# A change to a kernel

A Trainium2 kernel in raw Bass. Each change is traced through the code before it is run; then its result is given, and at the end why.

## The inputs

From the reference program:

~~~python
kernel_name = 'mk_xattn_ffn_d2_seqx_r8_d7d098'
~~~

The reference program's inputs, by name, type and shape:

~~~text
x: float32 [8, 128, 512]
ctx_4096: float32 [8, 128, 512]
mask_1x1xSxS2_ff0: float32 [1, 1, 128, 128]
mask_BxSxS2_bk0: bool [8, 128, 128]
L0_xattn_Wq: float32 [4096, 512]
L0_xattn_Wk: float32 [1024, 512]
L0_xattn_Wv: float32 [1024, 512]
L0_xattn_Wo: float32 [512, 4096]
L0_xattn_q_norm_w: float32 [128]
L0_xattn_k_norm_w: float32 [128]
L0_ffn_A_w: float32 [512, 512]
L0_ffn_B_w: float32 [512, 512]
L0_ffn_Wq_w: float32 [16, 512]
L0_ffn_keys: float32 [64, 16]
L1_xattn_position_bias: float32 [32, 128, 128]
L1_xattn_ln_weight: float32 [512]
L1_xattn_w_q: float32 [4096, 512]
L1_xattn_w_k: float32 [4096, 512]
L1_xattn_w_v: float32 [4096, 512]
L1_xattn_w_out: float32 [512, 4096]
L1_ffn_w1: int32 [5504, 64]
L1_ffn_s1: float32 [11008]
L1_ffn_w2: int32 [5504, 64]
L1_ffn_s2: float32 [11008]
L1_ffn_w3: int32 [5504, 64]
L1_ffn_s3: float32 [11008]
~~~

## The kernel

This version passes the check below. Parts that the changes do not touch are left out, as marked.

~~~python
from contextlib import ExitStack
import concourse.bass as bass
from concourse import mybir
F32 = mybir.dt.float32
F32R = mybir.dt.float32r
I32 = mybir.dt.int32
U8 = mybir.dt.uint8
ALU = mybir.AluOpType
ACT = mybir.ActivationFunctionType
AX = mybir.AxisListType
P = 128
D = 512
KT = D // P
NB = 8
TOK = NB * P
HALF = TOK // 2
H = 32
KVH = 8
GH = H // KVH
GROUPS = H // GH
# ... lines 21 to 27 left out
class Chunks:
    def __init__(self, before, pattern, times=1):
        self.pattern, self.times = pattern, times
        self.c0, self.p0, self.d0 = (before.c1, before.p1, before.d1) if before else (0, 0, 0)
# ... lines 32 to 39 left out
    def high(self, t, i):
        return t * self.n + (self.c0 + i + 1)
    def low(self, t, i):
        kind = self.pattern[i]
        done = self.pattern[: i + 1].count(kind)
        if kind == "P":
            return "P", t * self.np + (self.p0 + done)
        return "D", t * self.nd + (self.d0 + done)
# ... lines 48 to 50 left out
):
    kv_c = Chunks(None, "DPDPDPDP" "DPDP" "PPPPPPPPPPPP")
    q0_c = Chunks(kv_c, "PDPD")
    l0_c = Chunks(q0_c, "PPDDDPPP", GROUPS - 1)
    l0e_c = Chunks(l0_c, "PDDD")
    F0_R, F0_A, F0_Y, F0_B, F0_K, F0_V, F0_X, F0_Q, F0_Q1, F0_K1, F0_N = 0, 1, 5, 9, 13, 14, 18, 22, 23, 24, 25
    f0_c = Chunks(l0e_c, "P" * F0_N)
    l1_c = Chunks(f0_c, "PPPP" * GH, GROUPS - 1)
    l1e_c = Chunks(l1_c, "PPP" "PPP" "P" "P")
    L1E = {(0, "o"): 0, (0, "q"): 1, (0, "k"): 2, (1, "o"): 3, (1, "q"): 4, (1, "k"): 5, (2, "o"): 6, (3, "o"): 7}
    with ExitStack() as top:
        def alloc(stack, name, shape, dt=F32):
            return stack.enter_context(nc.sbuf_tensor(name, shape, dt))
# ... lines 64 to 89 left out
        sc0 = alloc(top, "sc0", [P, 8, GH])
        with ExitStack() as s:
            v0 = alloc(s, "v0", [P, NB, KVH * P])
            k_t = alloc(s, "k_t", [P, KVH * TOK])
            w_o0 = alloc(s, "w_o0", [P, 2, GH, D], F32R)
            with ExitStack() as s2:
                kv_w1 = alloc(s2, "kv_w1", [P, 2, KT, D], F32R)
                k_raw = alloc(s2, "k_raw", [P, 4, D])
                k_sq = alloc(s2, "k_sq", [P, D])
            with ExitStack() as s2:
                q_raw = alloc(s2, "q_raw", [P, 2, D])
                q_sq = alloc(s2, "q_sq", [P, D])
# ... lines 102 to 110 stand in the diff
            w_v1 = alloc(s, "w_v1", [P, 2, KT, D], F32R)
            w_o1 = alloc(s, "w_o1", [P, 2, 2, D], F32R)
            k_t1 = alloc(s, "k_t1", [P, 2, TOK])
            v1 = alloc(s, "v1", [P, NB, D])
            with ExitStack() as s2:
                z = alloc(s2, "z", [P, NB, D])
                z_t = alloc(s2, "z_t", [P, 2, 2, D], F32R)
                qr = alloc(s2, "qr", [RD, TOK])
                scr = alloc(s2, "scr", [P, NB, NE])
                top1 = alloc(s2, "top1", [P, NB, 8])
# ... lines 121 to 128 left out
            with ExitStack() as s2:
# ... lines 130 to 134 left out
                o_t1 = alloc(s2, "o_t1", [P, 2, 2, TOK], F32R)
# ... lines 136 to 150 left out
        bank = top.enter_context(nc.psum_tensor("bank", [P, 8, 512], F32))
        raw_loaded = [sem(f"raw_loaded{i}") for i in range(RAW)]
        w_high, w_low_p, w_low_d = sem("w_high"), sem("w_low_pool"), sem("w_low_vector")
        x_loaded, small_loaded, keys_loaded, lnw_loaded = sem("x_loaded"), sem("small_loaded"), sem("keys_loaded"), sem("lnw_loaded")
        ones_set, ident_set, qk_w_set, mask_set = sem("ones_set"), sem("ident_set"), sem("qk_w_set"), sem("mask_set")
        kv_mm, kv_out, k_squared, k_sum, k_eps, k_rstd, k_hat, kt_mm, kt_out = (
            sem(n) for n in ("kv_mm", "kv_out", "k_squared", "k_sum", "k_eps", "k_rstd", "k_hat", "kt_mm", "kt_out"))
# ... lines 158 to 167 stand in the diff
                "r_mm", "r_out", "sc_mm", "sc_out", "t1", "rep1", "t2", "rep2", "sel", "sub", "exp", "gated", "sum", "inv",
                "gate", "z_mm", "z_out", "z_gated", "zt_mm", "zt_high", "zt_low", "mm", "added"))
        (q1_mm, k1_mm, q1_out, k1_out, v1_mm, v1_out, s1_mm, s1_biased, s1_masked, s1_max, s1_floor, p1_exp, p1_guard, p1_inv, p1_norm, pt1_mm, pt1_out,
         pv1_mm, ot1_high, ot1_low, o1_mm, x1_added) = (
            sem("a1_" + n) for n in (
                "q_mm", "k_mm", "q_out", "k_out", "v_mm", "v_out", "s_mm", "s_biased", "s_masked", "s_max", "s_floor", "p_exp", "p_guard", "p_inv", "p_norm",
                "pt_mm", "pt_out", "pv_mm", "ot_high", "ot_low", "o_mm", "x_added"))
        bias_loaded = [sem(f"bias_loaded{i}") for i in range(2)]
        pk_loaded = [sem(f"packed_loaded{i}") for i in range(3)]
        unpacked, scaled, f1_high, f1_low, ab_mm, silu_done, h_done, h_high, h_low, f1_mm, f1_added = (
            sem("f1_" + n) for n in ("unpacked", "scaled", "high", "low", "ab_mm", "silu", "h", "h_high", "h_low", "mm", "added"))
        stored = sem("stored")
        block = top.enter_context(nc.Block())
        def wait_low(eng, chunks, t, i):
            kind, n = chunks.low(t, i)
            eng.wait_ge(w_low_p if kind == "P" else w_low_d, n)
        def wait_lows(eng, chunks, t, first, last):
            for kind in "PD":
                own = [i for i in range(first, last + 1) if chunks.pattern[i] == kind]
                if own:
                    wait_low(eng, chunks, t, own[-1])
        def load(sp, chunks, t, i, src):
# ... lines 190 to 194 left out
            else:
                before, tb, ib = owner(chunks, t, r)
                wait_low(sp, before, tb, ib)
            sp.dma_start(raw[:, chunks.slot(i), :], src).then_inc(raw_loaded[chunks.slot(i)], 16)
        order = [kv_c, q0_c, l0_c, l0e_c, f0_c, l1_c, l1e_c]
        def owner(chunks, t, r):
# ... lines 201 to 208 left out
            at = b.n * b.times + r
            return b, at // b.n, at % b.n
        def high(act, chunks, t, i, dst):
            act.wait_ge(raw_loaded[chunks.slot(i)], chunks.loaded(t, i))
            act.activation(dst, raw[:, chunks.slot(i), :], ACT.Copy).then_inc(w_high, 1)
        def low(eng, chunks, t, i, dst, dst_high):
            eng.wait_ge(w_high, chunks.high(t, i))
            eng.tensor_tensor(dst, raw[:, chunks.slot(i), :], dst_high.bitcast(F32), ALU.subtract).then_inc(
                w_low_p if chunks.pattern[i] == "P" else w_low_d, 1)
        def product(pe, dst, terms, first=True, final=True, before=None):
            n = len(terms)
            for k, ((lh, ll), (rh, rl)) in enumerate(terms):
                if before:
                    before(k)
                pe.matmul(dst, lh, rh, start=(first and k == 0), stop=False)
                pe.matmul(dst, lh, rl, start=False, stop=False)
                last = pe.matmul(dst, ll, rh, start=False, stop=(final and k == n - 1))
            return last
        def xn_tile(b):
            return [(xn_t[:, 0, kt, b * P:(b + 1) * P], xn_t[:, 1, kt, b * P:(b + 1) * P]) for kt in range(KT)]
        def xn_half(f):
            return [(xn_t[:, 0, kt, f * HALF:(f + 1) * HALF], xn_t[:, 1, kt, f * HALF:(f + 1) * HALF]) for kt in range(KT)]
        def ctx_tile(b):
            return [(wide[:, 0, kt, b * P:(b + 1) * P], wide[:, 1, kt, b * P:(b + 1) * P]) for kt in range(KT)]
        def heads4(ap):
            return ap.rearrange("p (h n) -> p h n", h=GH)
        def over(ap, n):
            return ap.unsqueeze(2).broadcast_to([P, ap.shape[1], n])
        def repeat(ap, n):
            return ap.unsqueeze(1).broadcast_to([P, n, ap.shape[1]])
        def transposes(pe, dst, src):
# ... lines 240 to 246 stand in the diff
            dve.wait_ge(L["stats"], b + 1)
            dve.bn_aggr(mv[:, b, :], st[:, b, :]).then_inc(L["aggr"], 1)
            if b % 4 == 3:
                dve.wait_ge(L["aggr"], b + 1)
                dve.tensor_scalar(ve[:, b - 3:b + 1], mv[:, b - 3:b + 1, 1], EPS, None, ALU.add).then_inc(L["eps"], 1)
        def ln_rstd(pool, i, f):
            L = ln_sems[i]
            pool.wait_ge(L["eps"], f + 1)
            pool.tensor_tensor(rs[:, 4 * f:4 * f + 4], ve[:, 4 * f:4 * f + 4], minus_half[:, 0:4], ALU.pow).then_inc(L["rstd"], 1)
        def ln_nmr(dve, i, f):
            L = ln_sems[i]
            dve.wait_ge(L["rstd"], f + 1)
            dve.scalar_tensor_tensor(nmr[:, 4 * f:4 * f + 4], mv[:, 4 * f:4 * f + 4, 0], -1.0, rs[:, 4 * f:4 * f + 4],
                                     ALU.mult, ALU.mult).then_inc(L["nmr"], 1)
        def ln_apply(act, i, b):
            L = ln_sems[i]
            act.wait_ge(L["nmr"], b // 4 + 1)
            if b >= 2:
                act.wait_ge(L["tr"], b - 1)
            act.activation(xn[:, b % 2, :], x[:, b, :], ACT.Identity, bias=nmr[:, b:b + 1], scale=rs[:, b:b + 1]).then_inc(L["xn"], 1)
        def ln_transpose(pe, i, b, src=None, ready=None):
            L = ln_sems[i]
            pe.wait_ge(ready or L["xn"], b + 1)
            if b >= 2:
                pe.wait_ge(L["low"], b - 1)
            transposes(pe, LN_BANKS[i][b % 2], (src or xn)[:, b % 2, :]).then_inc(L["tr"], 1)
        def ln_high(act, i, b):
            L = ln_sems[i]
            act.wait_ge(L["tr"], b + 1)
            act.activation(xn_t[:, 0, :, b * P:(b + 1) * P], heads4(bank[:, LN_BANKS[i][b % 2], :]), ACT.Copy).then_inc(L["high"], 1)
        def ln_low(dve, i, b):
            L = ln_sems[i]
            dve.wait_ge(L["high"], b + 1)
            dve.tensor_tensor(xn_t[:, 1, :, b * P:(b + 1) * P], heads4(bank[:, LN_BANKS[i][b % 2], :]),
                              xn_t[:, 0, :, b * P:(b + 1) * P].bitcast(F32), ALU.subtract).then_inc(L["low"], 1)
        def kv_slot(m, part, kt):
            return (w_o0 if m % 2 == 0 else kv_w1)[:, part, kt, :]
# ... lines 284 to 286 left out
            return ("ctx", 1, i - 8) if i < 12 else ("w", 1 + (i - 12) // 4, i % 4)
        def kv_dst(i, part):
            what, m, kt = kv_what(i)
            return wide[:, part, kt, m * HALF:(m + 1) * HALF] if what == "ctx" else kv_slot(m, part, kt)
# ... lines 291 to 296 stand in the diff
            if i == 20:
                eng.wait_ge(kv_mm, 16)
        def wq_slot(par, part, kt):
            if isinstance(par, int):
                return wide[:, part, kt, par * D:(par + 1) * D]
            return wide[:, part, kt, bass.ds(par * D, D)]
        L0_ITEMS = [("q", 0, 0), ("o", 0, 1), ("o", 1, 1), ("o", 2, 2), ("o", 3, 2), ("q", 1, 3), ("q", 2, 4), ("q", 3, 5)]
        def l0_items(g, b, last):
            if last:
                return [(l0e_c, 0, k, "o", k) for k, bb in enumerate((1, 1, 2, 2)) if bb == b]
            return [(l0_c, g, k, what, piece) for k, (what, piece, bb) in enumerate(L0_ITEMS) if bb == b]
        def l0_dst(g, what, piece, part):
# ... lines 309 to 314 stand in the diff
                else:
                    eng.wait_ge(o_mm, 8 * g)
        def f0_dst(i, part):
            if i == F0_R:
# ... lines 319 to 329 left out
            w, head = {F0_K: (w_k1, 0), F0_Q: (w_q1, 0), F0_Q1: (w_q1, 1), F0_K1: (w_k1, 1)}[i]
# ... lines 331 to 378 left out
        def l1_free(eng, g, j, what):
            if what == "q":
                eng.wait_ge(k1_mm, 8 * g + 2 * j + 2)
            if what == "o" and not (isinstance(g, int) and g == 0 and j < 2):
                eng.wait_ge(o1_mm, 16 * g + 8 * (j // 2))
            if what == "v" and j == 0:
                eng.wait_ge(v1_mm, 8 * g + 8)
# ... lines 386 to 390 left out
        def tiles(eng, body):
            for t in range(3):
                body(t, t % 2)
            with eng.Fori(1, (HT - 3) // 2) as i:
                body(i * 2 + 1, 1)
                body(i * 2 + 2, 0)
            for t in range(HT - 2, HT + 1):
                body(t, t % 2)
        @block.sync
# ... lines 400 to 406 stand in the diff
                load(sp, q0_c, 0, i, l0_q[0, i])
            def group(g, first, last):
                for b in range(NB):
                    for chunks, t, i, what, piece in l0_items(g, b, last):
                        if what == "o":
                            h = GH * g + piece
                            src = l0_o[h] if isinstance(h, int) else l0_o[bass.ds(h, 1)].rearrange("a p n -> (a p) n")
                        else:
                            src = l0_q[g + 1, piece] if isinstance(g, int) else l0_q[bass.ds(g + 1, 1), piece].rearrange("a p n -> (a p) n")
                        load(sp, chunks, t, i, src)
            groups(sp, group)
            for i in range(f0_c.n):
                load(sp, f0_c, 0, i, f0_src(i))
                if i == F0_K:
                    sp.wait_ge(o_mm, 64)
                    sp.dma_start(lnw[:, :], ln_w.partition_broadcast(P)).then_inc(lnw_loaded, 16)
            sp.wait_ge(ln_sems[2]["tr"], NB)
            for h in range(2):
                sp.dma_start(b_sb[:, h, :], bias[h]).then_inc(bias_loaded[h], 16)
            def group1(g, first, last):
                for j in range(GH):
                    for chunks, t, i, what in l1_items(g, j, last):
                        load(sp, chunks, t, i, l1_src(g, j, what))
                    if not (last and j >= 2):
                        n = 4 * g + j
                        src = bias[n + 2] if isinstance(n, int) else bias[bass.ds(n + 2, 1)].rearrange("a p n -> (a p) n")
                        sp.wait_ge(s1_biased, 2 * n + 2)
                        sp.dma_start(b_sb[:, j % 2, :], src).then_inc(bias_loaded[j % 2], 16)
# ... lines 435 to 437 left out
            def packed(t, first=False):
                for k, (p, s_) in enumerate(((f1_p1, f1_s1), (f1_p3, f1_s3), (f1_p2, f1_s2))):
                    if not first:
                        sp.wait_ge(scaled, 3 * (t - 1) + k + 1)
                    for dst, src in ((pk, p), (ps, s_)):
                        at = src[t] if isinstance(t, int) else src[bass.ds(t, 1)].rearrange("a p n -> (a p) n")
                        sp.dma_start(dst[:, k, :], at).then_inc(pk_loaded[k], 16)
# ... lines 445 to 452 left out
        def _(pool):
            pool.memset(minus_half[:, :], -0.5).then_inc(ones_set, 1)
            pool.memset(ident[:, :], 0.0).then_inc(ident_set, 1)
            pool.wait_ge(ident_set, 1)
# ... lines 457 to 475 stand in the diff
            def square(s, b):
                pool.wait_ge(q_out, s + 1)
                if not (isinstance(s, int) and s == 0):
                    pool.wait_ge(q_sum, s)
                pool.tensor_tensor(q_sq[:, :], q_raw[:, b % 2, :], q_raw[:, b % 2, :], ALU.mult).then_inc(q_squared, 1)
            def normalise(s, b):
                pool.wait_ge(q_eps, s + 1)
                if not (isinstance(s, int) and s == 0):
                    pool.wait_ge(q_hat, s)
                pool.tensor_tensor(sc0[:, 4, :], sc0[:, 3, :], minus_half[:, 0:GH], ALU.pow).then_inc(q_rstd, 1)
                pool.wait_ge(q_rstd, s + 1)
                q = heads4(q_raw[:, b % 2, :])
                pool.tensor_tensor(q, q, over(sc0[:, 4, :], P), ALU.mult).then_inc(q_hat, 1)
# ... lines 489 to 515 left out
            def residual(f):
                for b in range(4 * f, 4 * f + 4):
                    pool.wait_ge(ln_sems[2]["xn"], b + 1)
                    pool.tensor_tensor(x[:, b, :], x[:, b, :], xn[:, b % 2, :], ALU.add).then_inc(ln2_res, 1)
# ... lines 520 to 532 left out
            def low1(t, par, k, dst):
                pool.wait_ge(f1_high, 3 * t + k + 1)
                pool.tensor_tensor(dst[:, par, 1, :], dq[:, k, :], dst[:, par, 0, :].bitcast(F32), ALU.subtract).then_inc(f1_low, 1)
# ... lines 536 to 540 left out
            def tile(t, par):
                if isinstance(t, int) and t + 1 >= HT:
                    return
                for k, w in enumerate((w_g, w_u, w_d)):
                    low1(t + 1, 1 - par, k, w)
            tiles(pool, tile)
        @block.scalar
        def _(act):
            for dst, src in ((m0[:, :], mask0), (qn_w[:, :], q_norm), (kn_w[:, :], k_norm), (m1u[:, :, :], mask1), (shl[:, :], shift_l),
                             (shr[:, :], shift_r), (keys[:, :], f0_keys)):
                act.dma_start(dst, src).then_inc(small_loaded, 16)
            def kv_high(i):
                kv_free(act, i)
# ... lines 554 to 563 stand in the diff
                    if i >= 4:
                        act.wait_ge(kt_mm, i - 3)
                    act.activation(k_raw[:, i % 4, :], bank[:, i % 2, :], ACT.Copy)
                    if i >= 1:
# ... lines 568 to 594 stand in the diff
                    act.wait_ge(o_mm, s - 1)
                act.activation(o_t0[:, b % 2, 0, :], bank[:, 5, :], ACT.Copy).then_inc(ot_high, 1)
            def high0(i):
                f0_free(act, i)
                high(act, f0_c, 0, i, f0_dst(i, 0))
            def w_highs(g, b, items):
                for chunks, t, i, what, piece in items:
                    l0_free(act, g, b, what, piece)
                    high(act, chunks, t, i, l0_dst(g, what, piece, 0))
            def group(g, first, last):
                for b in range(NB):
                    s = NB * g + b
                    head = first and b == 0
# ... lines 608 to 612 left out
                    act.wait_ge(s_max, s + 1)
                    if not head:
                        act.wait_ge(pt_mm, s)
                    for h in range(GH):
                        e = act.activation(p0[:, h, :], sm0[:, h, :], ACT.Exp, bias=sc0[:, 5, h:h + 1], accum_out=sc0[:, 6, h:h + 1])
                    e.then_inc(p_exp, 1)
# ... lines 619 to 730 left out
            def group1(g, first, last):
                for j in range(GH):
                    n = 4 * g + j
                    head0 = first and j == 0
                    end = last and j == GH - 1
                    items = l1_items(g, j, last)
                    def item(k):
                        if k < len(items):
                            chunks, t, i, what = items[k]
# ... lines 740 to 811 left out
            def tile(t, par):
                first = isinstance(t, int) and t == 0
                end = t if isinstance(t, int) else 0
# ... lines 815 to 824 left out
        def _(dve):
# ... lines 826 to 833 left out
            for i in range(20):
                if i < 16:
                    dve.wait_ge(kv_out, i + 1)
                    if i >= 1:
                        dve.wait_ge(k_eps, i)
                    dve.tensor_reduce(sc0[:, 0, :], heads4(k_sq[:, :]), AX.X, ALU.add).then_inc(k_sum, 1)
# ... lines 840 to 842 left out
                    dve.tensor_scalar(sc0[:, 1, :], sc0[:, 0, :], EPS * P, None, ALU.add).then_inc(k_eps, 1)
# ... lines 844 to 847 left out
                    dve.tensor_tensor(kr, kr, over(sc0[:, 2, :], P), ALU.mult).then_inc(k_hat, 1)
                if 3 <= i < 19:
                    k = i - 3
                    m, b = k // 8, k % 8
# ... lines 852 to 862 stand in the diff
                lows(q0_c, 0, c, lambda q: wq_slot(0, q, c))
            def q_sums(s):
                dve.wait_ge(q_squared, s + 1)
                if not (isinstance(s, int) and s == 0):
                    dve.wait_ge(q_eps, s)
                dve.tensor_reduce(sc0[:, 7, :], heads4(q_sq[:, :]), AX.X, ALU.add).then_inc(q_sum, 1)
                dve.wait_ge(q_sum, s + 1)
                if not (isinstance(s, int) and s == 0):
                    dve.wait_ge(q_rstd, s)
                dve.tensor_scalar(sc0[:, 3, :], sc0[:, 7, :], EPS * P, None, ALU.add).then_inc(q_eps, 1)
            def qt_evac(s):
                dve.wait_ge(qt_mm, s + 1)
                if not (isinstance(s, int) and s == 0):
                    dve.wait_ge(s_mm, s)
                dve.tensor_copy(q_t[:, :], bank[:, 2, :]).then_inc(qt_out, 1)
# ... lines 878 to 886 stand in the diff
            def w_lows(g, b, last):
                for chunks, t, i, what, piece in l0_items(g, b, last):
                    if chunks.pattern[i] == "D":
                        low(dve, chunks, t, i, l0_dst(g, what, piece, 1), l0_dst(g, what, piece, 0))
            def group(g, first, last):
                for b in range(NB):
                    s = NB * g + b
                    head = first and b == 0
                    dve.wait_ge(s_mm, s + 1)
                    if not head:
                        dve.wait_ge(p_exp, s)
                    dve.tensor_tensor(sm0[:, :, :], heads4(bank[:, 4, :]), repeat(m0[:, :], GH), ALU.add).then_inc(s_masked, 1)
                    dve.wait_ge(s_masked, s + 1)
                    dve.tensor_reduce(sc0[:, 5, :], sm0[:, :, :], AX.X, ALU.max, negate=True).then_inc(s_max, 1)
# ... lines 901 to 907 stand in the diff
                        if not (first and b == 3):
                            dve.wait_ge(x_added, s - 3)
                        add_x(s - 3, b - 3)
                        if last and b >= 3:
                            dve.wait_ge(x_added, s - 2)
                            ln_stats(dve, 1, b - 3)
                    dve.wait_ge(p_exp, s + 1)
                    if not head:
                        dve.wait_ge(p_norm, s)
                    dve.reciprocal(sc0[:, 0, :], sc0[:, 6, :]).then_inc(p_inv, 1)
                    dve.wait_ge(p_inv, s + 1)
                    dve.tensor_tensor(p0[:, :, :], p0[:, :, :], over(sc0[:, 0, :], P), ALU.mult).then_inc(p_norm, 1)
                    if not (last and b == 7):
                        qt_evac(s + 1)
                    if not head:
# ... lines 923 to 925 left out
                    if b != 2:
                        w_lows(g, b, last)
                    if last and b == 6:
# ... lines 929 to 934 stand in the diff
                add_x(s - NB + b, b)
                dve.wait_ge(x_added, s - NB + b + 1)
                ln_stats(dve, 1, b)
# ... lines 938 to 943 left out
            ln_nmr(dve, 1, 1)
# ... lines 945 to 954 left out
            dve.tensor_tensor(gate[:, :, :], scr[:, :, :], top1[:, :, 0:1].broadcast_to([P, NB, NE]), ALU.subtract).then_inc(sub_done, 1)
# ... lines 956 to 967 left out
            dve.tensor_reduce(gsum[:, :], gate[:, :, :], AX.X, ALU.add).then_inc(g_sum, 1)
# ... lines 969 to 1042 left out
            def group1(g, first, last):
                for j in range(GH):
                    n = 4 * g + j
                    head0 = first and j == 0
                    par = j % 2
                    for f in range(2):
                        k = 2 * n + f
                        dve.wait_ge(s1_mm, k + 1)
                        if f == 0:
                            dve.wait_ge(bias_loaded[par], 16 * ((GH // 2) * g + j // 2 + 1))
                        if not head0:
                            dve.wait_ge(p1_exp, k - 1)
                        dve.tensor_tensor(sm1[:, f], bank[:, 2 + f, :].rearrange("p (b n) -> p b n", b=4), repeat(b_sb[:, par, :], 4),
                                          ALU.add).then_inc(s1_biased, 1)
                        dve.wait_ge(s1_biased, k + 1)
                        dve.tensor_tensor(sm1[:, f], sm1[:, f], m1[:, 4 * f:4 * f + 4, :], ALU.add).then_inc(s1_masked, 1)
# ... lines 1059 to 1070 left out
                    for f in range(2):
# ... lines 1072 to 1075 left out
                        dve.tensor_tensor(o_t1[:, par, 1, f * HALF:(f + 1) * HALF], bank[:, 5, :],
                                          o_t1[:, par, 0, f * HALF:(f + 1) * HALF].bitcast(F32), ALU.subtract).then_inc(ot1_low, 1)
                    for b in range(NB if j % 2 else 0):
                        u = 16 * g + 8 * (j // 2) + b
                        dve.wait_ge(o1_mm, u + 1)
                        if not (first and j == 1):
# ... lines 1082 to 1088 stand in the diff
                            if b == 5:
                                ln_nmr(dve, 3, 0)
            groups(dve, group1)
            for b in range(4):
                ln_low(dve, 3, b)
                if b == 0:
                    ln_nmr(dve, 3, 1)
# ... lines 1096 to 1101 left out
            def tile(t, par):
                first = isinstance(t, int) and t == 0
                end = t if isinstance(t, int) else 1
                for f in range(2):
                    if end < HT:
# ... lines 1107 to 1111 left out
                        dve.tensor_tensor(h_t[:, par, 1, f * HALF:(f + 1) * HALF], hf[:, f, :],
                                          h_t[:, par, 0, f * HALF:(f + 1) * HALF].bitcast(F32), ALU.subtract).then_inc(h_low, 1)
                    for b in range(4 * f, 4 * f + 4) if not first else ():
                        dve.wait_ge(f1_mm, NB * t - NB + b + 1)
                        if not (isinstance(t, int) and t == 1):
                            dve.wait_ge(f1_added, NB * t - 2 * NB + b + 1)
                        dve.tensor_tensor(x[:, b, :], bank[:, 4 + b % 4, :], x[:, b, :], ALU.add).then_inc(f1_added, 1)
                    if end + 2 < HT:
                        for k in range(3):
                            (scale if f else unpack)(t + 2, k)
            tiles(dve, tile)
# ... lines 1123 to 1128 stand in the diff
                if i == 0:
                    before = lambda kt: wait_lows(pe, kv_c, 0, 2 * kt, 2 * kt + 1)
                elif i == 4:
                    before = lambda kt: wait_lows(pe, kv_c, 0, 8 + kt, 8 + kt)
                elif b == 0:
# ... lines 1134 to 1140 stand in the diff
                    pe.wait_ge(k_hat, k + 1)
# ... lines 1142 to 1175 stand in the diff
                    pe.wait_ge(x_added, s)
                product(pe, bank[:, 1, :], [((o_t0[:, b % 2, 0, h * P:(h + 1) * P], o_t0[:, b % 2, 1, h * P:(h + 1) * P]),
                                             (w_o0[:, 0, h, :], w_o0[:, 1, h, :])) for h in range(GH)], before=before).then_inc(o_mm, 1)
            def group(g, first, last):
                for b in range(NB):
                    s = NB * g + b
                    head = first and b == 0
                    pe.wait_ge(qt_out, s + 1)
                    if not head:
                        pe.wait_ge(s_masked, s)
                    at = g * TOK + b * P
# ... lines 1187 to 1192 left out
                    if not (last and b >= 6):
                        if b < 6:
                            q_mms(s + 2, b + 2, g % 2, None)
                        else:
                            need = (lambda kt: wait_lows(pe, l0_c, g, 4 + kt if kt else 0, 4 + kt if kt else 0)) if b == 6 else None
# ... lines 1198 to 1219 left out
            def router(f):
                pe.wait_ge(ln_sems[1]["low"], 4 * f + 4)
# ... lines 1222 to 1225 left out
                terms = [((w_r[:, 0, kt * P:(kt + 1) * P], w_r[:, 1, kt * P:(kt + 1) * P]), r) for kt, r in enumerate(xn_half(f))]
# ... lines 1227 to 1278 left out
            for b in range(NB):
# ... lines 1280 to 1284 left out
                terms = [((z_t[:, b % 2, 0, kt * P:(kt + 1) * P], z_t[:, b % 2, 1, kt * P:(kt + 1) * P]),
# ... lines 1286 to 1289 left out
            def qk(n, j, k, pieces=range(KT)):
# ... lines 1291 to 1313 left out
            wait_lows(pe, f0_c, 0, F0_X, F0_X + 3)
# ... lines 1315 to 1322 left out
            wait_lows(pe, f0_c, 0, F0_Q, F0_Q)
            pe.wait_ge(ln_sems[2]["low"], 4)
# ... lines 1325 to 1328 left out
            pe.wait_ge(ln_sems[2]["low"], NB)
            qk(0, 0, 1)
            def group1(g, first, last):
                for j in range(GH):
                    n = 4 * g + j
                    head0 = first and j == 0
                    end = last and j == GH - 1
                    for f in range(2):
                        pe.wait_ge(q1_out, 2 * n + f + 1)
                        pe.wait_ge(k1_out, 2 * n + f + 1)
                        if not head0:
                            pe.wait_ge(s1_biased, 2 * n - 1 + f)
                        elif f == 0:
                            pe.wait_ge(ln_sems[2]["low"], NB)
                        for b in range(4):
                            at = (4 * f + b) * P
                            mm = pe.matmul(bank[:, 2 + f, b * P:(b + 1) * P], q_t1[:, j % 2, at:at + P], k_t1[:, j % 2, at:at + P],
# ... lines 1346 to 1362 stand in the diff
                            pe.wait_ge(pt1_out, 2 * n + f)
                        transposes(pe, 4, p1[:, f].rearrange("p b n -> p (b n)")).then_inc(pt1_mm, 1)
                        if not end:
                            if f == 0:
# ... lines 1367 to 1372 stand in the diff
                        if j == 0 and f == 0:
                            pe.wait_ge(v1_out, 8 * g + 8)
                        for b in range(4):
# ... lines 1376 to 1378 left out
                    if j % 2:
                        if last:
                            wait_lows(pe, l1e_c, 0, L1E[(j, "o")], L1E[(j, "o")])
                        else:
                            wait_lows(pe, l1_c, g, 4 * j, 4 * j)
# ... lines 1384 to 1390 stand in the diff
                        terms = [((o_t1[:, h, 0, b * P:(b + 1) * P], o_t1[:, h, 1, b * P:(b + 1) * P]), (w_o1[:, h, 0, :], w_o1[:, h, 1, :]))
                                 for h in range(2)]
                        product(pe, bank[:, 6 + b % 2, :], terms).then_inc(o1_mm, 1)
                    if j == GH - 1 and not last:
                        wait_lows(pe, l1_c, g, 15, 15)
# ... lines 1396 to 1398 left out
            for b in range(4):
                ln_transpose(pe, 3, b)
            def gate_up(t, par, f):
# ... lines 1402 to 1404 left out
                if first:
                    pe.wait_ge(ln_sems[3]["low"], 4 * f + 4)
                for k, w in enumerate((w_g, w_u)):
                    if not first:
                        pe.wait_ge(h_done, 2 * t + f - 1)
                    terms = [((w[:, par, 0, kt * P:(kt + 1) * P], w[:, par, 1, kt * P:(kt + 1) * P]), r) for kt, r in enumerate(xn_half(f))]
                    product(pe, bank[:, 2 * f + k, :], terms).then_inc(ab_mm, 1)
            def down(t, par, b, reused=True):
# ... lines 1413 to 1415 left out
                product(pe, bank[:, 4 + b % 4, :], [((h_t[:, par, 0, b * P:(b + 1) * P], h_t[:, par, 1, b * P:(b + 1) * P]),
                                                     (w_d[:, par, 0, :], w_d[:, par, 1, :]))]).then_inc(f1_mm, 1)
            def tile(t, par):
                first = isinstance(t, int) and t == 0
                end = t if isinstance(t, int) else 1
# ... lines 1421 to 1482 left out
~~~

## The check

Each version is built for the chip and then run in the instruction-level simulator with its race detector on. The run must end, and the outputs must be finite and agree with the reference within bounds. A version can fail by a data race, a semaphore race, a deadlock, NaN or inf, wrong values, a read of memory that it has not written, or a refusal by the build. The simulator fills memory that was never written with NaN and refuses most reads of bytes that still belong to an earlier tile. The race detector takes semaphore waits and drains, with what follows from them, as order. Queue order serves between TensorE's matmuls and transposes, except in the row-tile case below; on another engine it does not order a compute instruction's write after an earlier compute instruction's read, whatever the distance. It also counts as data races, when nothing orders them, two engines on one PSUM bank and 32-partition quadrant, reads included; two matmuls from different row tiles of one tiling mode into one bank and quadrant; and two Pool instructions in which different Q7 cores both read or both write the same 16 partitions, the cores being counted from each operand's start partition. A wait on an engine's compute instruction covers its earlier compute instructions. Most reads of SBUF or PSUM bytes last written under another tensor's name are refused, padding included.

## Change 1, to the kernel above

~~~diff
--- before.py
+++ after.py
@@ -102,9 +102,9 @@
                 q_t = alloc(s2, "q_t", [P, D])
                 sm0 = alloc(s2, "sm0", [P, GH, P])
                 p0 = alloc(s2, "p0", [P, GH, P])
-                p_t0 = alloc(s2, "p_t0", [P, D])
+                p_t0 = alloc(s2, "p_t0", [P, 2, D], F32R)
                 o_t0 = alloc(s2, "o_t0", [P, 2, 2, D], F32R)
-                v_st = alloc(s2, "v_st", [P, 2, P])
+                v_st = alloc(s2, "v_st", [P, 2, 2, P], F32R)
         with ExitStack() as s:
             w_q1 = alloc(s, "w_q1", [P, 2, 2, D], F32R)
             w_k1 = alloc(s, "w_k1", [P, 2, 2, D], F32R)
@@ -158,10 +158,10 @@
         ln_sems = [{n: sem(f"ln{i}_{n}") for n in ("stats", "aggr", "eps", "rstd", "nmr", "xn", "tr", "high", "low")} for i in range(4)]
         ln2_ss, ln2_eps, ln2_rr, ln2_res, ln2_w = (sem("ln2_" + n) for n in ("ss", "e2", "rr", "res", "w"))
         (q_mm, q_out, q_squared, q_sum, q_eps, q_rstd, q_hat, qt_mm, qt_out, s_mm, s_masked, s_max, p_exp, p_inv, p_norm,
-         pt_mm, pt_out, v_staged, pv_mm, ot_high, ot_low, o_mm, x_added) = (
+         pt_mm, pt_out, pt_low, v_high, v_staged, pv_mm, ot_high, ot_low, o_mm, x_added) = (
             sem("a0_" + n) for n in (
                 "q_mm", "q_out", "q_squared", "q_sum", "q_eps", "q_rstd", "q_hat", "qt_mm", "qt_out", "s_mm", "s_masked",
-                "s_max", "p_exp", "p_inv", "p_norm", "pt_mm", "pt_out", "v_staged", "pv_mm", "ot_high", "ot_low", "o_mm", "x_added"))
+                "s_max", "p_exp", "p_inv", "p_norm", "pt_mm", "pt_out", "pt_low", "v_high", "v_staged", "pv_mm", "ot_high", "ot_low", "o_mm", "x_added"))
         (r_mm, r_out, sc_mm, sc_out, t1_done, rep1_done, t2_done, rep2_done, sel_done, sub_done, exp_done, gated, g_sum, g_inv,
          g_done, z_mm, z_out, z_gated, zt_mm, zt_high, zt_low, f0_mm, f0_added) = (
             sem("f0_" + n) for n in (
@@ -240,7 +240,8 @@
             for k in range(4):
                 last = pe.transpose(bank[:, dst, k * P:(k + 1) * P], src[:, k * P:(k + 1) * P], ident[:, :])
             return last
-        LN_BANKS = ((4, 5), (6, 7), (2, 3), (2, 3))
+        LN_BANKS = ((4, 5), (6, 7), (2, 3), (4, 5))
+        LAST_BANKS = (6, 7, 0, 1, 2, 3, 6, 7)
         def ln_stats(dve, i, b):
             L = ln_sems[i]
             dve.bn_stats(st[:, b, :], x[:, b, :]).then_inc(L["stats"], 1)
@@ -291,6 +292,9 @@
         def kv_src(i):
             what, m, kt = kv_what(i)
             return ctx_t[m, kt] if what == "ctx" else (l0_k if m < 2 else l0_v)[m % 2, kt]
+        KV_AHEAD = {i: c for first, chunk in ((1, 12), (9, 16), (17, 20)) for i, c in zip(range(first, first + 4), range(chunk, chunk + 4))}
+        def kv_bank(i):
+            return i % 2 if i < 28 else 6 + i % 2
         def kv_free(eng, i):
             if i == 16:
                 eng.wait_ge(kv_mm, 8)
@@ -309,6 +313,8 @@
             return w_o0[:, part, piece, :] if what == "o" else wq_slot((g + 1) % 2, part, piece)
         def l0_free(eng, g, b, what, piece):
             first = isinstance(g, int) and g == 0
+            if what == "q" and piece == 0 and first:
+                eng.wait_ge(kv_mm, 32)
             if what == "o" and piece == 0:
                 if first:
                     eng.wait_ge(kv_mm, 32)
@@ -400,7 +406,7 @@
         def _(sp):
             for i in range(kv_c.n):
                 load(sp, kv_c, 0, i, kv_src(i))
-                if i == 11:
+                if i == 15:
                     for b in range(NB):
                         sp.dma_start(x[:, b, :], x_in[b]).then_inc(x_loaded, 16)
             for i in range(4):
@@ -457,19 +463,21 @@
             pool.affine_select(out=ident[:, :], in_=ident[:, :], compare_op=ALU.not_equal, fill=1.0, base=0,
                                pattern=[[-1, P]], channel_multiplier=1).then_inc(ident_set, 1)
             pool.wait_ge(ones_set, 1)
-            at = {0: range(0, 12), 1: range(12, 16), 9: range(16, 20), 17: range(20, 24)}
+            def kv_low(c):
+                if kv_c.pattern[c] == "P":
+                    low(pool, kv_c, 0, c, kv_dst(c, 1), kv_dst(c, 0))
+            for c in range(12):
+                kv_low(c)
             for i in range(24):
-                for c in at.get(i, ()):
-                    if kv_c.pattern[c] == "P":
-                        low(pool, kv_c, 0, c, kv_dst(c, 1), kv_dst(c, 0))
                 if i < 16:
                     pool.wait_ge(k_eps, i + 1)
                     if i >= 1:
                         pool.wait_ge(k_hat, i)
                     pool.tensor_tensor(sc0[:, 2, :], sc0[:, 1, :], minus_half[:, 0:GH], ALU.pow).then_inc(k_rstd, 1)
-                if i == 16:
-                    ln_rstd(pool, 0, 0)
-                    ln_rstd(pool, 0, 1)
+                if i in KV_AHEAD:
+                    kv_low(KV_AHEAD[i])
+                if i in (12, 16):
+                    ln_rstd(pool, 0, i // 4 - 3)
             for c in range(4):
                 if q0_c.pattern[c] == "P":
                     low(pool, q0_c, 0, c, wq_slot(0, 1, c), wq_slot(0, 0, c))
@@ -554,10 +562,12 @@
                 high(act, kv_c, 0, i, kv_dst(i, 0))
             for i in range(12):
                 kv_high(i)
-            ahead = {1: range(12, 16), 9: range(16, 20), 17: range(20, 24)}
+            def q_evac(s, b):
+                act.wait_ge(q_mm, s + 1)
+                if not (isinstance(s, int) and s < 2):
+                    act.wait_ge(qt_mm, s - 1)
+                act.activation(q_raw[:, b % 2, :], bank[:, 0, :], ACT.Copy).then_inc(q_out, 1)
             for i in range(32):
-                for c in ahead.get(i, ()):
-                    kv_high(c)
                 m, b = i // 8, i % 8
                 act.wait_ge(kv_mm, i + 1)
                 if m < 2:
@@ -568,27 +578,23 @@
                         act.wait_ge(k_sum, i)
                     act.activation(k_sq[:, :], bank[:, i % 2, :], ACT.Square).then_inc(kv_out, 1)
                 else:
-                    act.activation(v0[:, b, (m - 2) * D:(m - 1) * D], bank[:, i % 2, :], ACT.Copy).then_inc(kv_out, 1)
-                if 20 <= i < 20 + NB:
-                    ln_apply(act, 0, i - 20)
-                if 22 <= i < 22 + NB:
-                    ln_high(act, 0, i - 22)
-            for c in range(4):
-                if c == 0:
-                    act.wait_ge(kv_mm, 32)
-                high(act, q0_c, 0, c, wq_slot(0, 0, c))
-            def q_evac(s, b):
-                act.wait_ge(q_mm, s + 1)
-                if not (isinstance(s, int) and s < 2):
-                    act.wait_ge(qt_mm, s - 1)
-                act.activation(q_raw[:, b % 2, :], bank[:, 0, :], ACT.Copy).then_inc(q_out, 1)
-            q_evac(0, 0)
-            q_evac(1, 1)
+                    act.activation(v0[:, b, (m - 2) * D:(m - 1) * D], bank[:, kv_bank(i), :], ACT.Copy).then_inc(kv_out, 1)
+                if i in KV_AHEAD:
+                    kv_high(KV_AHEAD[i])
+                if 17 <= i < 17 + NB:
+                    ln_apply(act, 0, i - 17)
+                if 19 <= i < 19 + NB:
+                    ln_high(act, 0, i - 19)
+                if i == 28:
+                    for c in range(4):
+                        high(act, q0_c, 0, c, wq_slot(0, 0, c))
+                if i in (29, 30):
+                    q_evac(i - 29, i - 29)
             def pt_evac(s):
                 act.wait_ge(pt_mm, s + 1)
                 if not (isinstance(s, int) and s == 0):
                     act.wait_ge(pv_mm, s)
-                act.activation(p_t0[:, :], bank[:, 3, :], ACT.Copy).then_inc(pt_out, 1)
+                act.activation(p_t0[:, 0, :], bank[:, 3, :], ACT.Copy).then_inc(pt_out, 1)
             def ot_evac(s, b):
                 act.wait_ge(pv_mm, s + 1)
                 if not (isinstance(s, int) and s < 2):
@@ -852,11 +858,12 @@
                     dve.wait_ge(kt_mm, k + 1)
                     dst = k_t[:, :].rearrange("p (g t) -> p g t", g=KVH)[:, 4 * m:4 * m + 4, b * P:(b + 1) * P]
                     dve.tensor_scalar(dst, heads4(bank[:, 2, :]), qk_w[:, 0:1], None, ALU.mult).then_inc(kt_out, 1)
-            dve.wait_ge(x_loaded, 16 * NB)
-            for b in range(NB):
-                ln_stats(dve, 0, b)
-            ln_nmr(dve, 0, 0)
-            ln_nmr(dve, 0, 1)
+                if i == 8:
+                    dve.wait_ge(x_loaded, 16 * NB)
+                if 8 <= i < 8 + NB:
+                    ln_stats(dve, 0, i - 8)
+                if i in (14, 18):
+                    ln_nmr(dve, 0, (i - 14) // 4)
             for b in range(NB):
                 ln_low(dve, 0, b)
             for c in range(4):
@@ -878,9 +885,13 @@
             q_sums(0)
             q_sums(1)
             qt_evac(0)
+            dve.wait_ge(kv_out, 32)
             def add_x(s, b):
                 dve.wait_ge(o_mm, s + 1)
                 dve.tensor_tensor(x[:, b % NB, :], bank[:, 1, :], x[:, b % NB, :], ALU.add).then_inc(x_added, 1)
+            def pt_lo(s):
+                dve.wait_ge(pt_out, s + 1)
+                dve.tensor_tensor(p_t0[:, 1, :], bank[:, 3, :], p_t0[:, 0, :].bitcast(F32), ALU.subtract).then_inc(pt_low, 1)
             def ot_lo(s, b):
                 dve.wait_ge(ot_high, s + 1)
                 dve.tensor_tensor(o_t0[:, b % 2, 1, :], bank[:, 5, :], o_t0[:, b % 2, 0, :].bitcast(F32), ALU.subtract).then_inc(ot_low, 1)
@@ -901,7 +912,11 @@
                     if not (first and b < 2):
                         dve.wait_ge(pv_mm, s - 1)
                     src = v0[:, b, g * P:(g + 1) * P] if isinstance(g, int) else v0[:, b, bass.ds(g * P, P)]
-                    dve.tensor_copy(v_st[:, b % 2, :], src).then_inc(v_staged, 1)
+                    dve.tensor_copy(v_st[:, b % 2, 0, :], src).then_inc(v_high, 1)
+                    if not head:
+                        pt_lo(s - 1)
+                    dve.wait_ge(v_high, s + 1)
+                    dve.tensor_tensor(v_st[:, b % 2, 1, :], src, v_st[:, b % 2, 0, :].bitcast(F32), ALU.subtract).then_inc(v_staged, 1)
                     if b == 2:
                         w_lows(g, b, last)
                     if not (first and b < 3):
@@ -929,6 +944,7 @@
                         ln_nmr(dve, 1, 0)
             groups(dve, group)
             s = NB * GROUPS
+            pt_lo(s - 1)
             ln_low(dve, 1, 0)
             ln_low(dve, 1, 1)
             def last_x(b):
@@ -1082,7 +1098,8 @@
                             dve.wait_ge(x1_added, u - 7)
                         elif b == 0:
                             dve.wait_ge(ln2_res, NB)
-                        dve.tensor_tensor(x[:, b, :], bank[:, 6 + b % 2, :], x[:, b, :], ALU.add).then_inc(x1_added, 1)
+                        src = LAST_BANKS[b] if last and j == 3 else 6 + b % 2
+                        dve.tensor_tensor(x[:, b, :], bank[:, src, :], x[:, b, :], ALU.add).then_inc(x1_added, 1)
                         if last and j == 3:
                             dve.wait_ge(x1_added, u + 1)
                             ln_stats(dve, 3, b)
@@ -1123,6 +1140,16 @@
         @block.tensor
         def _(pe):
             pe.wait_ge(ident_set, 2)
+            def q_mms(s, b, par, before):
+                if not (isinstance(s, int) and s == 0):
+                    pe.wait_ge(q_out, s)
+                product(pe, bank[:, 0, :], [(l, (wq_slot(par, 0, kt), wq_slot(par, 1, kt))) for kt, l in enumerate(xn_tile(b % NB))],
+                        before=before).then_inc(q_mm, 1)
+            def q_transposes(s, b):
+                pe.wait_ge(q_hat, s + 1)
+                if not (isinstance(s, int) and s == 0):
+                    pe.wait_ge(qt_out, s)
+                transposes(pe, 2, q_raw[:, b % 2, :]).then_inc(qt_mm, 1)
             for i in range(32):
                 m, b = i // 8, i % 8
                 before = None
@@ -1134,7 +1161,7 @@
                     before = lambda kt: wait_lows(pe, kv_c, 0, 8 + 4 * m + kt, 8 + 4 * m + kt)
                 if i >= 2:
                     pe.wait_ge(kv_out, i - 1)
-                product(pe, bank[:, i % 2, :], [(l, (kv_slot(m, 0, kt), kv_slot(m, 1, kt))) for kt, l in enumerate(ctx_tile(b))],
+                product(pe, bank[:, kv_bank(i), :], [(l, (kv_slot(m, 0, kt), kv_slot(m, 1, kt))) for kt, l in enumerate(ctx_tile(b))],
                         before=before).then_inc(kv_mm, 1)
                 if 3 <= i < 19:
                     k = i - 3
@@ -1142,34 +1169,26 @@
                     if k >= 1:
                         pe.wait_ge(kt_out, k)
                     transposes(pe, 2, k_raw[:, k % 4, :]).then_inc(kt_mm, 1)
-                if 22 <= i < 22 + NB:
-                    ln_transpose(pe, 0, i - 22)
-            def q_mms(s, b, par, before):
-                if not (isinstance(s, int) and s == 0):
-                    pe.wait_ge(q_out, s)
-                product(pe, bank[:, 0, :], [(l, (wq_slot(par, 0, kt), wq_slot(par, 1, kt))) for kt, l in enumerate(xn_tile(b % NB))],
-                        before=before).then_inc(q_mm, 1)
-            def q_transposes(s, b):
-                pe.wait_ge(q_hat, s + 1)
-                if not (isinstance(s, int) and s == 0):
-                    pe.wait_ge(qt_out, s)
-                transposes(pe, 2, q_raw[:, b % 2, :]).then_inc(qt_mm, 1)
-            pe.wait_ge(ln_sems[0]["low"], NB)
-            pe.wait_ge(kt_out, 16)
-            q_mms(0, 0, 0, lambda kt: wait_lows(pe, q0_c, 0, kt, kt))
-            q_mms(1, 1, 0, None)
-            q_transposes(0, 0)
+                if 19 <= i < 19 + NB:
+                    ln_transpose(pe, 0, i - 19)
+                if i == 29:
+                    pe.wait_ge(ln_sems[0]["low"], NB)
+                    pe.wait_ge(kt_out, 16)
+                    q_mms(0, 0, 0, lambda kt: wait_lows(pe, q0_c, 0, kt, kt))
+                if i == 30:
+                    q_mms(1, 1, 0, None)
+                    q_transposes(0, 0)
             def pt(s):
                 pe.wait_ge(p_norm, s + 1)
                 if not (isinstance(s, int) and s == 0):
-                    pe.wait_ge(pt_out, s)
+                    pe.wait_ge(pt_low, s)
                 transposes(pe, 3, p0[:, :, :].rearrange("p h n -> p (h n)")).then_inc(pt_mm, 1)
             def pv(s, b):
-                pe.wait_ge(pt_out, s + 1)
                 pe.wait_ge(v_staged, s + 1)
+                pe.wait_ge(pt_low, s + 1)
                 if not (isinstance(s, int) and s == 0):
                     pe.wait_ge(ot_low, s)
-                pe.matmul(bank[:, 5, :], v_st[:, b % 2, :], p_t0[:, :], start=True, stop=True).then_inc(pv_mm, 1)
+                product(pe, bank[:, 5, :], [((v_st[:, b % 2, 0, :], v_st[:, b % 2, 1, :]), (p_t0[:, 0, :], p_t0[:, 1, :]))]).then_inc(pv_mm, 1)
             def project(s, b, before=None):
                 pe.wait_ge(ot_low, s + 1)
                 if not (isinstance(s, int) and s == 0):
@@ -1346,17 +1365,29 @@
                                            start=True, stop=True)
                         mm.then_inc(s1_mm, 1)
                     if not end:
-                        if first and j == 0:
-                            wait_lows(pe, f0_c, 0, F0_Q1, F0_K1)
-                        elif last and j >= 1:
-                            wait_lows(pe, l1e_c, 0, L1E[(j - 1, "q")], L1E[(j - 1, "k")])
-                        elif j == 0:
-                            wait_lows(pe, l1_c, g - 1, 13, 14)
-                        else:
-                            wait_lows(pe, l1_c, g, 4 * j - 3, 4 * j - 2)
+                        def next_w(what):
+                            k = "qk".index(what)
+                            if first and j == 0:
+                                wait_low(pe, f0_c, 0, F0_Q1 + k)
+                            elif last and j >= 1:
+                                wait_low(pe, l1e_c, 0, L1E[(j - 1, what)])
+                            elif j == 0:
+                                wait_low(pe, l1_c, g - 1, 13 + k)
+                            else:
+                                wait_low(pe, l1_c, g, 4 * j - 3 + k)
+                        next_w("q")
                         qk(n + 1, j + 1, 0)
                         qk(n + 1, j + 1, 1)
+                        next_w("k")
                         qk(n + 1, j + 1, 2, range(0, 2))
+                    def half_out(b, h):
+                        terms = [((o_t1[:, h, 0, b * P:(b + 1) * P], o_t1[:, h, 1, b * P:(b + 1) * P]), (w_o1[:, h, 0, :], w_o1[:, h, 1, :]))]
+                        return product(pe, bank[:, LAST_BANKS[b], :], terms, first=h == 0, final=h == 1)
+                    if end:
+                        wait_low(pe, l1e_c, 0, L1E[(2, "o")])
+                        pe.wait_ge(x1_added, 16 * g + 8)
+                        for b in range(4):
+                            half_out(b, 0)
                     for f in range(2):
                         pe.wait_ge(p1_norm, 2 * n + f + 1)
                         if not (head0 and f == 0):
@@ -1367,6 +1398,9 @@
                                 qk(n + 1, j + 1, 2, range(2, 4))
                             else:
                                 qk(n + 1, j + 1, 3)
+                        if end:
+                            pe.wait_ge(s1_biased, 2 * n + f + 1)
+                            half_out(4 + f, 0)
                         pe.wait_ge(pt1_out, 2 * n + f + 1)
                         if not (head0 and f == 0):
                             pe.wait_ge(ot1_low, 2 * n + f)
@@ -1384,7 +1418,12 @@
                     for b in range(NB if j % 2 else 0):
                         pe.wait_ge(ot1_low, 2 * n + b // 4 + 1)
                         u = 16 * g + 8 * (j // 2) + b
-                        if not (first and j == 1 and b < 2):
+                        if end and b < 6:
+                            half_out(b, 1).then_inc(o1_mm, 1)
+                            continue
+                        if end:
+                            pe.wait_ge(x1_added, u - 5)
+                        elif not (first and j == 1 and b < 2):
                             pe.wait_ge(x1_added, u - 1)
                         if j == 1 and b < 2:
                             pe.wait_ge(v1_out, 8 * g + 8)
~~~

### Trace

1. Hunks in order.
- Allocs: `p_t0` becomes [P,2,D] F32R, `v_st` [P,2,2,P] F32R.
- New semaphores `pt_low`, `v_high`.
- `LN_BANKS[3]` moves to (4,5); `LAST_BANKS = (6,7,0,1,2,3,6,7)`.
- `KV_AHEAD` {1..4→12..15, 9..12→16..19, 17..20→20..23}; `kv_bank(i)` is 6/7 for i ≥ 28.
- `l0_free`: first q piece waits `kv_mm` 32.
- SP: `x` loads move after chunk 15.
- Pool: one kv low per trip; `ln_rstd` at i = 12, 16.
- ACT: kv highs per trip; LN0 earlier; q0 highs at i = 28 without `kv_mm` 32; `q_evac` at 29, 30; `pt_evac` writes part 0.
- DVE: LN0 stats in the loop; `kv_out` 32 wait; `pt_lo`; `v_st` in two parts; last adds from `LAST_BANKS`.
- PE: `q_mms`, `q_transposes` inside the kv loop; `pt`/`pv` on `pt_low`; `next_w`; `half_out`.

2. Interleaved kv chunks: do weights arrive in time? ACT writes chunk 12 after `kv_mm` 2, chunk 16 at i = 9 (`kv_free` needs `kv_mm` 8), chunk 20 at i = 17 (needs 16). PE needs 12..15 at i = 8, 16..19 at i = 16, 20..23 at i = 24. Pool lows chunk 15 at i = 4 after `k_eps` 5, which needs `kv_out` 5, reachable with m = 0 weights. SP: chunk 15's load needs only earlier lows, so the `x` loads follow by about trip 4; DVE waits `x_loaded` 128 at i = 8. SP's chunks 16.. come after and depend on Pool lows only. `w_high` still counts 0..23, then q0 24..27, in chunk order. No cycle.

3. LN0. `eps` reaches 1 at DVE i = 11, 2 at i = 15. Pool `ln_rstd(0,0)` at i = 12, `(0,1)` at 16; `ln_nmr` at DVE 14, 18. ACT applies b at i = 17+b, PE transposes at 19+b into banks 4/5, ACT highs at 19+b, DVE lows after its loop (which needs `kt_mm` 16, PE i = 18). `ln_apply(2)` at i = 19 waits `tr` 1, PE i = 19, which needs `kv_out` 18 and `xn` 1: met. The chain ends at i = 26.

4. q0 highs at ACT i = 28 write `wide[:, 0, c, 0:512]`. With D = HALF = 512 these are the ctx columns of m = 0, read by `ctx_tile(b)` for b < 4; the last reader is i = 27 (b = 3). ACT has waited `kv_mm` 29. Trips 28..31 read columns 512..1023 only. The lows on Pool and DVE wait `w_high` and inherit that order. Columns 512.. (`wq_slot(1)`) are guarded by the new `kv_mm` 32 wait in `l0_free`. Closed.

5. Banks in the kv tail. i = 26 uses bank 0, 27 bank 1, 28..31 banks 6,7,6,7. PE i = 29 has waited `kv_out` 28, so bank 0 is evacuated before `q_mms(0)`. PE i = 30 waits `kv_out` 29, freeing bank 6; `q_mms(1)` waits `q_out` 1 (ACT i = 29). `q_transposes(0,0)` waits `q_hat` 1: Pool's square needs `q_out` 1, `q_sums(0)` follows. ACT i = 30 needs `kv_mm` 31 and `q_mm` 2, both issued before the transposes. The Pool prologue and lines 878–884 are partly left out. Bank 2 is covered by `kt_out` 16.

6. Aliased scratch. `q_raw`, `q_sq` sit in a scope opened after the one holding `kv_w1`, `k_raw`, `k_sq` closes. `kv_w1` is [P,2,4,512] fp32 = 16384 bytes at the scope's start; `q_raw` (4096 bytes), `q_sq` (2048), `q_t` (2048), `sm0`, `p0` take the same start, so `q_raw` covers bytes 0..4095 of `kv_w1`: part 0, kt 0 and 1. `kv_slot(m, ...)` returns `kv_w1` for odd m, so m = 3 (i = 24..31) reads it. Is `q_raw` written before those reads end?
- Before: ACT waited `kv_mm` 32 ahead of the q0 highs, then `q_evac`. That wait went with the removed block.
- Now `q_evac(0,0)` runs at ACT i = 29 after `kv_mm` 30 and `q_mm` 1. It writes `q_raw[:, 0, :]` = `kv_w1[:, 0, 0, :]`.
- PE i = 30 waits `kv_out` 29 only (ACT i = 28), then reads `kv_slot(3, 0, 0)`. `q_mm` 1 covers PE up to i = 29. No wait orders ACT's write against PE i = 30's read.
- PE i = 31 waits `kv_out` 30, follows `q_mms(1)` (`q_out` 1) and `q_hat` 1: it reads `kv_w1` ordered after the overwrite, bytes last written under `q_raw`, refused.
The new `dve.wait_ge(kv_out, 32)` comes after `qt_evac(0)` and does not guard ACT or Pool writes.

7. Which is met first? On PE i = 29: product 29 (12 matmuls), then `q_mms(0)` (12 matmuls, `q_mm` 1), then product 30 begins at once with `matmul(dst, lh, rh)`, rh = `kv_w1[:, 0, 0, :]`; `kv_out` 29 was awaited... at i = 30 it needs ACT i = 28's copy, long done since `q_mms(0)` needed the q0 highs after it. ACT meanwhile wakes on `q_mm` 1 and writes the same bytes. Whichever is recorded second is unordered with the first. If PE reads first, ACT's write is a write-after-read race; if ACT writes first, the read is both a race and a read under another name. PE issues without any wait, so read first is likelier.

8. Remaining places. Growth of `p_t0`/`v_st`: +2048 and +1024 bytes, ending the scope at 4096+2048×4+4096+8192+2048 = 26624, equal to 16384+8192+2048 = 26624 of the kv scope; no growth. `pt_lo(s-1)` waits `pt_out` s; `pt(s)` waits `pt_low` s, so bank 3 is read by ACT then DVE in order. `pt_lo(s)` overwrites part 1 after `pt_out` s+1, which follows `pv_mm` s. `v_st` low waits `v_high` s+1. `half_out` opens one group per bank (6,7,0,1 then 2,3), after `x1_added` 16g+8 and `s1_biased`; b = 6, 7 wait `x1_added` u−5, covering b = 0, 1 adds. Freedom of banks 0/1 from `q1_out`/`k1_out` reads follows from the waits at the head of j = 3; v1's banks are left out. LN3 in banks 4/5 follows `ot1_low` 2n+2.

9. Weighing. The `q_raw`/`kv_w1` overlap fails on every schedule: the unordered pair ACT `q_evac(0,0)` against PE i = 30 comes first, the refused read at i = 31 after it. Forecast: a data race, with a stale-name read as the next candidate.

Verdict before the run: it fails with a data race (chance of passing: 10 in 100).

### Result

The version failed with a data race.

~~~text
RaceCondition: Single-core race (core 0)
WRITE(q_raw) without proper synchronization with prior op READ(kv_w1) which is PE instruction #471, but this WRITE is only synchronized with PE instructions through #468.
Prior Instruction I-6126 :  PE Matmult out=[dt.float32@bank_set+3072:[[4096, 128], [1, 512]]] in=[dt.float32r@kv_w1_set:[[4096, 128], [1, 512]], dt.float32r@wide_set+4864:[[8192, 128], [1, 128]]] start_tensor_calc=False stop_tensor_calc=False tile_size=(128, 128) tile_position=(0, 0) 
Current Instruction I-1454 : ACT Activation wait:S[a0_q_mm]>=1 out=[dt.float32@q_raw_set:[[1024, 128], [1, 512]]] in=[dt.float32@bank_set:[[4096, 128], [1, 512]], 0, 1, 0] func=ActivationFunctionType.Copy  update:S[a0_q_out]++1
~~~

## Trying a fix

Step 6 found this: `q_evac(0, 0)`, ordered through PE #468 by `a0_q_mm` 1, writes `q_raw` over `kv_w1`, which trip 30's matmul #471 reads. A repair must keep q scratch off `kv_w1`; reordering allocations also spares trip 31 and keeps the interleaving.

~~~diff
--- before.py
+++ after.py
@@ -94,7 +94,7 @@
             w_o0 = alloc(s, "w_o0", [P, 2, GH, D], F32R)
             with ExitStack() as s2:
-                kv_w1 = alloc(s2, "kv_w1", [P, 2, KT, D], F32R)
                 k_raw = alloc(s2, "k_raw", [P, 4, D])
                 k_sq = alloc(s2, "k_sq", [P, D])
+                kv_w1 = alloc(s2, "kv_w1", [P, 2, KT, D], F32R)
             with ExitStack() as s2:
                 q_raw = alloc(s2, "q_raw", [P, 2, D])
~~~

`k_raw` now takes bytes 0 to 8191, exactly those of `q_raw`, `q_sq` and `q_t`; its last transposes precede `q_mm` 1. `sm0` falls on `k_sq`, and `p0` onward on `kv_w1`, written only after `s_mm`, hence after trip 31. The total stays 26624 bytes. The remaining risk is a second fault in the left-out Pool prologue or in the split output banks; a pass is likely. Chance of passing: 86 in 100.

The patched version passed the check.

The run confirms that moving `kv_w1` last ends the reported race and exposes no second fault in the check; the patched version was not run on a chip. It cures the fault: the q scratch no longer lies on `kv_w1`. It gives up nothing of the change, since trips 29 and 30 keep `q_evac`. The "must" of the try is too strong: moving both `q_evac` calls behind `kv_mm` 32, with `q_mms(1)` and `q_transposes(0, 0)` after trip 31, would also end the race, but would cost that overlap.

## Why change 1 failed

The check's rule decides: on ACT, only a semaphore wait or a drain, with what follows from it, puts a write after another engine's earlier read of the same bytes, whatever the tensors' names. Before the change, both `q_evac` calls came after ACT's `kv_mm` 32 waits, in its trip 31 and ahead of the q0 highs; the change moved them ahead of the one in trip 31 and removed the other.

The code settles that a chip is harmed (not run): trip 31 follows `q_out` 1, so it multiplies by query values and `v0[:, 7, 512:1024]` is wrong.

The trace in hindsight. Step 6 decided it and holds. It assumed that the later scope starts at the same address, which the reported race bears out. The result settles step 7's doubt for this run: PE read first. The message names trip 30's third matmul, which reads the same `rh` as the first one quoted there. Step 2's "depend on Pool lows only" rested on the left-out `RAW` and `load` lines. Step 5 (Pool prologue) and step 8 (freedom of banks 0 to 3) rested partly on left-out lines; the patched version keeps those lines and passed the check. Step 5 is wrong that lines 878 to 884 are partly left out: the diff of change 1 prints them.

To carry over. When a write is moved earlier into the tail of a preceding phase, add up the byte offsets of the sibling allocation scopes to find which older tensors lie under the destination. Then check that the writer's waits, with what follows from them, cover the last access to those bytes under the older names.
